# A change to a kernel

A Trainium2 kernel in raw Bass for eight cores. Each change is traced through the code before it is run; then its result is given, and at the end why.

## The inputs

From the reference program:

~~~python
kernel_name = 'mk_sandwich_d1_jaxref_2048_ff61f4'
~~~

The reference program's inputs, by name, type and shape, before any split over the cores:

~~~text
L0_attn_hidden_states: float32 [2, 4096, 2048]
L0_attn_wq: float32 [2048, 2048]
L0_attn_bq: float32 [2048]
L0_attn_wk: float32 [2048, 2048]
L0_attn_bk: float32 [2048]
L0_attn_wv: float32 [2048, 2048]
L0_attn_bv: float32 [2048]
L0_attn_wo: float32 [2048, 2048]
L0_attn_bo: float32 [2048]
L0_ffn_W1: float32 [8192, 2048]
L0_ffn_W2: float32 [2048, 8192]
L0_ffn_W3: float32 [8192, 2048]
~~~

## The kernel

This version passes the check below.

~~~python
import numpy as np
import ml_dtypes
import contextlib
import concourse.bass as bass
import concourse.mybir as mybir
from concourse.bass_utils import run_bass_kernel_spmd
F32 = mybir.dt.float32
BF16 = mybir.dt.bfloat16
AF = mybir.ActivationFunctionType
ALU = mybir.AluOpType
bfloat16 = ml_dtypes.bfloat16
N_CORES = 8
D = 2048
HF = 8192
NH = 16
DH = 128
SB = 4096
SP = 1024
NJ = D // 128
NGH = HF // 128
TAU = SB // 128
NT = SP // 128
NCH = SB // 512
EXP_SHIFT = -12.0
EXP_SCALE = float(1.0 / np.sqrt(DH))
KB = 1024
NX = 6
NSLOT_X = 4
SPILL = NH - 2
PROJ = {}
for _i in range(10):
    _t0 = 3 * _i if _i < 9 else 29
    for _s, (_a, _b) in enumerate(((0, 5), (5, 10), (10, 16))):
        PROJ[_t0 + _s] = (_i, _a, _b)
UP = [(0, 0), (1, 0), ("T", 6), (2, 0), ("T", 7), (0, 1), (1, 1), (2, 1)]
UP += [(g, hh) for g in range(3, NGH) for hh in range(2)]
UNITS = [u for u in UP if u[0] != "T"]
UNIT_AT = {u: n for n, u in enumerate(UNITS)}
TILE_DONE = [max(UNIT_AT[(g, 0)], UNIT_AT[(g, 1)]) + 1 for g in range(NGH)]
def pairs_after(g):
    def below(a, b, o):
        yield a, b, o
        if 2 * o < NGH and (g + 1) % (4 * o) == 0:
            for x in (a, b):
                yield from below(x - 2 * o, x, 2 * o)
    if g % 2 == 1:
        yield from below(g - 1, g, 1)
PAIRS_AT = []
_left = []
for _n, (_g, _hh) in enumerate(UNITS):
    for _d in range(NGH):
        if TILE_DONE[_d] == _n:
            _left += list(pairs_after(_d))
    _take = _left[:3]
    _left = _left[3:]
    PAIRS_AT.append(_take)
LAST_PAIRS = _left + list(pairs_after(NGH - 1))
FINAL = []
for _a, _b, _o in LAST_PAIRS:
    if 2 * _o == NGH:
        FINAL += [_a, _b]
assert len(FINAL) == NGH and sum(map(len, PAIRS_AT)) + len(LAST_PAIRS) == 192
PLACE_AFTER = {}
_place = list(range(NGH))
_spare = NGH
PAIR_PLACES = []
for _a, _b, _o in [p for ps_ in PAIRS_AT for p in ps_] + LAST_PAIRS:
    PAIR_PLACES.append((_place[_a], _place[_b], _spare))
    _place[_b], _spare = _spare, _place[_b]
PLACE = _place
ORDER = [FINAL, FINAL, FINAL, sorted(range(NGH), key=lambda g: PLACE[g])]
FREED = [[n for n, g in enumerate(ORDER[3]) if PLACE[g] // 4 == i and PLACE[g] < 32] for i in range(NT)]
def ln_o(i):
    return 32 if i == 0 else 31 + 2 * i
def ln_y(i):
    return 34 + 2 * i if i < NT - 1 else 47
def ln_f(i):
    return 48 + i
def build_program():
    nc = bass.Bass("TRN2", target_bir_lowering=False)
    x_all = nc.dram_tensor("x_all", [SB, D], F32, kind="ExternalInput").ap()
    wq = nc.dram_tensor("wq", [NH, 128, NJ * 128], F32, kind="ExternalInput").ap()
    wk = nc.dram_tensor("wk", [NH, 128, NJ * 128], F32, kind="ExternalInput").ap()
    wv = nc.dram_tensor("wv", [NH // 2, 128, NJ * 256], F32, kind="ExternalInput").ap()
    wo = nc.dram_tensor("wo", [NH, 128, D], F32, kind="ExternalInput").ap()
    w13 = nc.dram_tensor("w13", [NGH, 128, 2 * NJ * 128], F32, kind="ExternalInput").ap()
    w2 = nc.dram_tensor("w2", [4 * NGH // 4, 128, 4 * 512], F32, kind="ExternalInput").ap()
    bcols = nc.dram_tensor("bcols", [128, 2 * NJ], F32, kind="ExternalInput").ap()
    brows = nc.dram_tensor("brows", [2, D], F32, kind="ExternalInput").ap()
    consts = nc.dram_tensor("consts", [128, 384], BF16, kind="ExternalInput").ap()
    out = nc.dram_tensor("out", [SP, D], F32, kind="ExternalOutput").ap()
    ot_d = nc.dram_tensor("ot_d", [SPILL, 128, SP], BF16).ap()
    y_d = nc.dram_tensor("y_d", [SP, D], F32).ap()
    B0 = 16512
    def at(name, cols, dtype, off):
        return nc.alloc_sbuf_tensor_at(name, [128, cols], dtype, offset=B0 + int(off))
    R = 128 * KB
    ident = at("ident", 128, BF16, R)
    h128 = at("h128", 128, BF16, R + 256)
    ones = at("ones", 128, BF16, R + 512)
    bcol = at("bcol", 2 * NJ, F32, R + 768)
    cst = at("cst", 8, F32, R + 896)
    st = at("st", 12 * 32, F32, R + 928)
    nc.const_aps.register(F32, 0.0, cst[:, 0:1])
    nc.const_aps.register(F32, EXP_SHIFT, cst[:, 1:2])
    R += 3 * KB
    brow = at("brow", D, BF16, R)
    xnT = at("xnT", 16 * SB, BF16, 0)
    WK = [at(f"WK{i}", NJ * 128, BF16, R + (4 + 4 * i) * KB) for i in range(2)]
    WV = at("WV", NJ * 256, BF16, R + 12 * KB)
    WQ = at("WQ", NJ * 128, BF16, R + 20 * KB)
    QT = [at(f"QT{i}", SP, BF16, R + (24 + 2 * i) * KB) for i in range(2)]
    KT = at("KT", SB, BF16, R + 28 * KB)
    V = at("V", TAU * 256, BF16, R + 36 * KB)
    PT = [at(f"PT{i}", SP, BF16, R + (52 + 2 * i) * KB) for i in range(3)]
    ACC = at("ACC", SP, F32, R + 58 * KB)
    HI = at("HI", SP, BF16, R + 62 * KB)
    LO = at("LO", SP, BF16, R + 64 * KB)
    RC = at("RC", 512, F32, R + 66 * KB)
    OF = at("OF", SP, F32, R + 68 * KB)
    OST = [at(f"OST{i}", SP, BF16, R + (72 + 2 * i) * KB) for i in range(2)]
    xin = [at(f"xin{i}", D, BF16, R + (52 + 4 * i) * KB) for i in range(NX)]
    WO = at("WO", NH * D, BF16, 0)
    OT = at("OT", NH * SP, BF16, 64 * KB)
    OY = [at("OY0", D, F32, R + 4 * KB), at("OY1", D, F32, R + 28 * KB), at("OY2", D, F32, R + 68 * KB)]
    XR = at("XR", D, F32, R + 12 * KB)
    YN = [at(f"YN{i}", D, BF16, R + (20 + 4 * i) * KB) for i in range(2)]
    yT = at("yT", NJ * SP, BF16, R + 36 * KB)
    SIL = [at(f"SIL{i}", 512, BF16, i * KB) for i in range(2)]
    HP = [at(f"HP{i}", 512, BF16, (2 + i) * KB) for i in range(2)]
    slots = [4 + 2 * i for i in range(46)] + [131 + 4 + 2 * i for i in range(16)] + [131 + 68 + 2 * i for i in range(4)]
    hid = [at(f"hid{i}", SP, BF16, slots[i] * KB) for i in range(NGH + 1)]
    W13 = [at(f"W13_{i}", 2 * NJ * 128, BF16, (96 + 8 * i) * KB) for i in range(4)]
    W2 = [at(f"W2_{i}", 4 * 512, BF16, (96 + 4 * i) * KB) for i in range(8)]
    FO = at("FO", NT * D, BF16, R + 36 * KB)
    YB = [at(f"YB{i}", D, F32, (4 + 8 * i) * KB) for i in range(NT)]
    psum = [nc.alloc_psum_tensor(f"ps{i}", [128, 512], F32) for i in range(8)]
    def bank(b):
        return psum[b][:, :]
    def st_at(n):
        return 32 * (n % NSLOT_X if n < 48 else NSLOT_X + n - 48)
    stack = contextlib.ExitStack()
    def sem(name):
        return stack.enter_context(nc.semaphore(name))
    with stack:
        s_const = sem("s_const")
        s_set = sem("s_set")
        s_brow = sem("s_brow")
        s_xin = [sem(f"s_xin{i}") for i in range(NX)]
        s_wk = [sem(f"s_wk{i}") for i in range(2)]
        s_wq = sem("s_wq")
        s_wv = sem("s_wv")
        s_dve = sem("s_dve")
        s_eps = sem("s_eps")
        s_sqrt = sem("s_sqrt")
        s_xn = sem("s_xn")
        s_tp = sem("s_tp")
        s_tev = sem("s_tev")
        s_kmm = sem("s_kmm")
        s_qmm = sem("s_qmm")
        s_vmm = sem("s_vmm")
        s_kev = sem("s_kev")
        s_qev = sem("s_qev")
        s_vev = sem("s_vev")
        s_s = sem("s_s")
        s_exp = sem("s_exp")
        s_pv = sem("s_pv")
        s_acc = sem("s_acc")
        s_hilo = sem("s_hilo")
        s_sum = sem("s_sum")
        s_rc = sem("s_rc")
        s_of = sem("s_of")
        s_on = sem("s_on")
        s_ost = [sem(f"s_ost{i}") for i in range(2)]
        s_ot = sem("s_ot")
        s_wo = sem("s_wo")
        s_o = sem("s_o")
        s_oev = sem("s_oev")
        s_nm = sem("s_nm")
        s_n1 = sem("s_n1")
        s_xr = sem("s_xr")
        s_y = sem("s_y")
        s_yst = [sem(f"s_yst{i}") for i in range(3)]
        s_yn = sem("s_yn")
        s_ytp = sem("s_ytp")
        s_ytev = sem("s_ytev")
        s_w13 = [sem(f"s_w13_{i}") for i in range(4)]
        s_w2 = [sem(f"s_w2_{i}") for i in range(8)]
        s_gate = sem("s_gate")
        s_lin = sem("s_lin")
        s_sil = sem("s_sil")
        s_hp = sem("s_hp")
        s_had = sem("s_had")
        s_hev = sem("s_hev")
        s_bf = sem("s_bf")
        s_down = sem("s_down")
        s_fin = sem("s_fin")
        s_feva = sem("s_feva")
        s_fevd = sem("s_fevd")
        s_yb = [sem(f"s_yb{i}") for i in range(NT)]
        s_ybn = sem("s_ybn")
        s_res = sem("s_res")
        s_out = sem("s_out")
        with nc.Block() as block:
            @block.gpsimd
            def _(e):
                def x_tile(n):
                    if n >= NX:
                        e.wait_ge(s_tp, 4 * (n - NX + 1))
                    e.dma_start(out=xin[n % NX][:, :], in_=x_all[n * 128:(n + 1) * 128, :]).then_inc(s_xin[n % NX], 16)
                def key_weights(h):
                    if h >= 2:
                        e.wait_ge(s_kmm, 8 * (h - 1))
                    e.dma_start(out=WK[h % 2][:, :], in_=wk[h]).then_inc(s_wk[h % 2], 16)
                def query_weights(h):
                    if h >= 1:
                        e.wait_ge(s_qmm, 2 * h)
                    e.dma_start(out=WQ[:, :], in_=wq[h]).then_inc(s_wq, 16)
                def value_weights(p):
                    if p >= 1:
                        e.wait_ge(s_vmm, 16 * p)
                    e.dma_start(out=WV[:, :], in_=wv[p]).then_inc(s_wv, 16)
                x_tile(0)
                x_tile(1)
                value_weights(0)
                x_tile(2)
                x_tile(3)
                key_weights(0)
                e.dma_start(out=brow[:, :], in_=brows[0:1, :].partition_broadcast(128)).then_inc(s_brow, 16)
                query_weights(0)
                for n in range(4, TAU):
                    x_tile(n)
                key_weights(1)
                query_weights(1)
                for h in range(NH - 2):
                    key_weights(h + 2)
                    if h % 2 == 0:
                        value_weights(h // 2 + 1)
                    query_weights(h + 2)
                for h in range(NH):
                    e.wait_ge(s_kmm, 8 * (NH - 1) + h // 4 + 1)
                    e.dma_start(out=WO[:, h * D:(h + 1) * D], in_=wo[h]).then_inc(s_wo, 16)
                e.wait_ge(s_vev, 8 * 16)
                e.dma_start(out=brow[:, :], in_=brows[1:2, :].partition_broadcast(128)).then_inc(s_brow, 16)
                for g in range(NGH):
                    if g < 4:
                        e.wait_ge(s_kmm, 8 * (NH - 1) + 7 + g // 2)
                    else:
                        e.wait_ge(s_lin, TILE_DONE[g - 4])
                    e.dma_start(out=W13[g % 4][:, :], in_=w13[g]).then_inc(s_w13[g % 4], 16)
                for k in range(4 * NGH // 4):
                    if k < 8:
                        e.wait_ge(s_lin, TILE_DONE[NGH - 4 + k // 2])
                    elif k % 16 == 7:
                        e.wait_ge(s_fin, NT * (k // 16))
                    else:
                        e.wait_ge(s_down, 15 * ((k - 8) // 16) + (k - 8) % 16 + 1)
                    e.dma_start(out=W2[k % 8][:, :], in_=w2[k]).then_inc(s_w2[k % 8], 16)
            @block.sync
            def _(e):
                e.dma_start(out=ident[:, :], in_=consts[:, 0:128]).then_inc(s_const, 16)
                e.dma_start(out=h128[:, :], in_=consts[:, 128:256]).then_inc(s_const, 16)
                e.dma_start(out=ones[:, :], in_=consts[:, 256:384]).then_inc(s_const, 16)
                e.dma_start(out=bcol[:, :], in_=bcols).then_inc(s_const, 16)
                for h in range(SPILL):
                    e.wait_ge(s_on, 2 * (h + 1))
                    e.dma_start(out=ot_d[h], in_=OST[h % 2][:, :]).then_inc(s_ost[h % 2], 16)
                e.wait_ge(s_kmm, 8 * (NH - 1) + 6)
                e.wait_ge(s_ost[0], 16 * (SPILL // 2))
                e.wait_ge(s_ost[1], 16 * (SPILL // 2))
                for h in range(SPILL):
                    e.dma_start(out=OT[:, h * SP:(h + 1) * SP], in_=ot_d[h]).then_inc(s_ot, 16)
                for i in range(NT):
                    if i == 0:
                        e.wait_ge(s_vmm, 8 * 16)
                    else:
                        e.wait_ge(s_y, i)
                    e.dma_start(out=XR[:, :], in_=x_all[i * 128:(i + 1) * 128, :]).then_inc(s_xr, 16)
                    if i > 0:
                        e.dma_start(out=y_d[(i - 1) * 128:i * 128, :], in_=OY[(i - 1) % 3][:, :]).then_inc(s_yst[(i - 1) % 3], 16)
                e.wait_ge(s_y, NT)
                e.dma_start(out=y_d[(NT - 1) * 128:NT * 128, :], in_=OY[(NT - 1) % 3][:, :]).then_inc(s_yst[(NT - 1) % 3], 16)
                for j in range(3):
                    e.wait_ge(s_yst[j], 16 * len(range(j, NT, 3)))
                for i in range(NT):
                    e.wait_ge(s_down, 45 + max(FREED[i]) // 4 + 1)
                    e.dma_start(out=YB[i][:, :], in_=y_d[i * 128:(i + 1) * 128, :]).then_inc(s_yb[i], 16)
                for i in range(NT):
                    e.wait_ge(s_res, i + 1)
                    e.dma_start(out=out[i * 128:(i + 1) * 128, :], in_=YB[i][:, :]).then_inc(s_out, 16)
                e.wait_ge(s_out, 16 * NT)
            @block.tensor
            def _(e):
                def chunk(c, kj):
                    return xnT[:, (c * NJ + kj) * 512:(c * NJ + kj + 1) * 512]
                def keys(h, c, b, a=0, z=NJ):
                    for kj in range(a, z):
                        last = e.matmul(bank(b), WK[h % 2][:, kj * 128:(kj + 1) * 128], chunk(c, kj),
                                        start=(kj == 0), stop=(kj == NJ - 1))
                    if z == NJ:
                        last.then_inc(s_kmm, 1)
                def queries(h, c, b, a=0, z=NJ):
                    for kj in range(a, z):
                        last = e.matmul(bank(b), WQ[:, kj * 128:(kj + 1) * 128], chunk(c, kj),
                                        start=(kj == 0), stop=(kj == NJ - 1))
                    if z == NJ:
                        last.then_inc(s_qmm, 1)
                def values(t, b):
                    for kj in range(NJ):
                        last = e.matmul(bank(b)[:, (t % 2) * 256:(t % 2 + 1) * 256],
                                        chunk(t // 4, kj)[:, (t % 4) * 128:(t % 4 + 1) * 128],
                                        WV[:, kj * 256:(kj + 1) * 256], start=(kj == 0), stop=(kj == NJ - 1))
                    if t % 2 == 1:
                        last.then_inc(s_vmm, 1)
                def four(b, src, s):
                    for u in range(4):
                        last = e.matmul(bank(b)[:, u * 128:(u + 1) * 128], src[:, u * 128:(u + 1) * 128], ident[:, :],
                                        start=(u == 0), stop=(u == 3))
                    last.then_inc(s, 1)
                def first_values(t):
                    if t == 0:
                        e.wait_ge(s_wv, 16)
                    e.wait_ge(s_tev, 4 * (t + 1))
                    if t % 2 == 0 and t >= 4:
                        e.wait_ge(s_vev, t // 2 - 1)
                    values(t, 4 + (t // 2) % 2)
                def first_keys(c):
                    if c == 0:
                        e.wait_ge(s_wk[0], 16)
                        e.wait_ge(s_wq, 16)
                    else:
                        e.wait_ge(s_kev, c)
                    keys(0, c, 6)
                    if c < 2:
                        if c == 1:
                            e.wait_ge(s_qev, 1)
                        queries(0, c, 7)
                e.wait_ge(s_const, 16 * 4)
                for n in range(TAU):
                    e.wait_ge(s_xn, n + 1)
                    for jb in range(4):
                        if n > 0:
                            e.wait_ge(s_tev, 4 * (n - 1) + jb + 1)
                        four(jb, xin[n % NX][:, jb * 512:(jb + 1) * 512], s_tp)
                    if n > 0:
                        first_values(n - 1)
                        if n % 4 == 0:
                            first_keys(n // 4 - 1)
                first_values(TAU - 1)
                first_keys(NCH - 1)
                def scores(h, t):
                    for hh in range(2):
                        m = 2 * (h * TAU + t) + hh
                        if t == 0:
                            e.wait_ge(s_qev, 2 * h + hh + 1)
                        if t % 4 == 0 and hh == 0:
                            e.wait_ge(s_kev, 8 * h + t // 4 + 1)
                        if m >= 3:
                            e.wait_ge(s_exp, m - 2)
                        e.matmul(bank(m % 3), KT[:, t * 128:(t + 1) * 128], QT[h % 2][:, hh * 512:(hh + 1) * 512],
                                 start=True, stop=True).then_inc(s_s, 1)
                def sums(h, hh):
                    e.wait_ge(s_hilo, h + 1)
                    if h > 0 or hh > 0:
                        e.wait_ge(s_rc, 8 * h + 4 * hh)
                    e.matmul(bank(3), ones[:, :], HI[:, hh * 512:(hh + 1) * 512], start=True, stop=False)
                    e.matmul(bank(3), ones[:, :], LO[:, hh * 512:(hh + 1) * 512], start=False, stop=True).then_inc(s_sum, 1)
                def project(h, t):
                    i, a, z = PROJ[t]
                    odd = (h - 1) % 2
                    b = 6 if odd else 6 + i % 2
                    if a == 0:
                        if i == 0:
                            e.wait_ge(s_wq, 16 * (h + 1))
                            e.wait_ge(s_kev, 8 * h - 1 if odd else 8 * h)
                        elif i == 1 and not odd:
                            e.wait_ge(s_vev, 8 * h + 8)
                            e.wait_ge(s_qev, 2 * h)
                        else:
                            back = i - 1 if odd else i - 2
                            if back < 2:
                                e.wait_ge(s_qev, 2 * h + back + 1)
                            else:
                                e.wait_ge(s_kev, 8 * h + back - 1)
                        if i == 2:
                            e.wait_ge(s_wk[h % 2], 16 * (h // 2 + 1))
                    if i < 2:
                        queries(h, i, b, a, z)
                    else:
                        keys(h, i - 2, b, a, z)
                def next_values(p, t):
                    if t == 0:
                        e.wait_ge(s_wv, 16 * (p + 1))
                        e.wait_ge(s_kev, 16 * p)
                    elif t % 2 == 0:
                        e.wait_ge(s_vev, 16 * p + t // 2)
                    values(t, 7)
                def accumulate(h, t):
                    n = h * TAU + t
                    if t % 2 == 0:
                        e.wait_ge(s_vev, 16 * (h // 2) + t // 2 + 1)
                    for hh in range(2):
                        e.wait_ge(s_exp, 2 * n + hh + 1)
                        if t == 0 and h > 0:
                            e.wait_ge(s_of, 2 * (h - 1) + hh + 1)
                        last = e.matmul(bank(4 + hh), V[:, t * 256 + (h % 2) * 128:t * 256 + (h % 2 + 1) * 128],
                                        PT[n % 3][:, hh * 512:(hh + 1) * 512], start=(t == 0), stop=(t == TAU - 1))
                    last.then_inc(s_pv, 1)
                e.wait_ge(s_tev, 4 * TAU)
                e.wait_ge(s_vev, 16)
                scores(0, 0)
                for h in range(NH):
                    for t in range(TAU):
                        if t + 1 < TAU:
                            scores(h, t + 1)
                        elif h + 1 < NH:
                            scores(h + 1, 0)
                        if h > 0 and t in (1, 6):
                            sums(h - 1, t // 6)
                        if h + 1 < NH and t in PROJ:
                            project(h + 1, t)
                        accumulate(h, t)
                        if h % 2 == 1 and h + 1 < NH:
                            next_values((h + 1) // 2, t)
                def project_out(i, dc, b, h0, h1):
                    for h in range(h0, h1):
                        last = e.matmul(bank(b), OT[:, h * SP + i * 128:h * SP + (i + 1) * 128],
                                        WO[:, h * D + dc * 512:h * D + (dc + 1) * 512], start=(h == 0), stop=(h == NH - 1))
                    if h1 == NH:
                        last.then_inc(s_o, 1)
                def turn(i):
                    e.wait_ge(s_yn, i + 1)
                    for jb in range(4):
                        q = 4 * i + jb
                        if q >= 2:
                            e.wait_ge(s_ytev, q - 1)
                        four(6 + q % 2, YN[i % 2][:, jb * 512:(jb + 1) * 512], s_ytp)
                FIRST = (0, 1, 2, 6)
                e.wait_ge(s_exp, 2 * NH * TAU)
                e.wait_ge(s_kev, 8 * NH)
                e.wait_ge(s_wo, 16 * NH)
                e.wait_ge(s_ot, 16 * SPILL)
                e.wait_ge(s_on, 2 * (NH - 1))
                for dc in range(4):
                    project_out(0, dc, FIRST[dc], 0, NH - 1)
                    if dc == 0:
                        sums(NH - 1, 0)
                    elif dc == 2:
                        sums(NH - 1, 1)
                e.wait_ge(s_on, 2 * NH)
                for dc in range(4):
                    project_out(0, dc, FIRST[dc], NH - 1, NH)
                for i in range(1, NT):
                    for dc in range(4):
                        k = 4 * (i - 1) + dc
                        if k < 3:
                            e.wait_ge(s_oev, k + 1)
                        elif k == 3:
                            e.wait_ge(s_rc, 8 * NH)
                        elif k < 6:
                            e.wait_ge(s_of, 2 * NH)
                        else:
                            e.wait_ge(s_oev, 4 + k - 5)
                        project_out(i, dc, k % 6, 0, NH)
                    if i >= 2:
                        if i == 2:
                            e.wait_ge(s_oev, 4)
                        turn(i - 2)
                def hadamard(n):
                    e.wait_ge(s_hp, n + 1)
                    if n >= 2:
                        e.wait_ge(s_hev, n - 1)
                    e.matmul(bank(4 + n % 2), h128[:, :], HP[n % 2][:, :], start=True, stop=True).then_inc(s_had, 1)
                e.wait_ge(s_oev, 4 * NT - 1)
                n = 0
                for g, hh in UP:
                    if g == "T":
                        turn(hh)
                        continue
                    e.wait_ge(s_w13[g % 4], 16 * (g // 4 + 1))
                    if hh == 0 and g == 0:
                        e.wait_ge(s_ytev, 16)
                    if hh == 1 and g == 0:
                        e.wait_ge(s_ytev, 32)
                    if n == 1:
                        e.wait_ge(s_oev, 4 * NT)
                    for w, s in ((0, s_gate), (1, s_lin)):
                        if n >= 2:
                            e.wait_ge(s_sil if w == 0 else s_hp, n - 1)
                        for kj in range(NJ):
                            last = e.matmul(bank(2 * w + n % 2), W13[g % 4][:, (w * NJ + kj) * 128:(w * NJ + kj + 1) * 128],
                                            yT[:, kj * SP + hh * 512:kj * SP + (hh + 1) * 512],
                                            start=(kj == 0), stop=(kj == NJ - 1))
                        last.then_inc(s, 1)
                    if n > 0:
                        hadamard(n - 1)
                    n += 1
                hadamard(n - 1)
                for c in range(4):
                    for j, g in enumerate(ORDER[c]):
                        k = c * 16 + j // 4
                        if j % 4 == 0:
                            e.wait_ge(s_w2[k % 8], 16 * (k // 8 + 1))
                        if c == 0:
                            e.wait_ge(s_bf, j // 2 + 1)
                            if j == 0:
                                e.wait_ge(s_sil, len(UNITS))
                                e.wait_ge(s_hp, len(UNITS))
                                e.wait_ge(s_hev, len(UNITS))
                        for i in range(NT):
                            if c > 0 and j == 0:
                                e.wait_ge(s_fevd if i % 2 == 0 else s_feva, 4 * (c - 1) + i // 2 + 1)
                            last = e.matmul(bank(i), hid[PLACE[g]][:, i * 128:(i + 1) * 128],
                                            W2[k % 8][:, (j % 4) * 512:(j % 4 + 1) * 512], start=(j == 0), stop=(j == NGH - 1))
                            if j == NGH - 1:
                                last.then_inc(s_fin, 1)
                        if j % 4 == 3 and j < NGH - 1:
                            last.then_inc(s_down, 1)
            @block.scalar
            def _(e):
                def root(n):
                    b = st_at(n)
                    e.wait_ge(s_eps, n + 1)
                    e.activation(st[:, b + 27:b + 28], st[:, b + 26:b + 27], AF.Sqrt).then_inc(s_sqrt, 1)
                def key_out(h, c, b):
                    e.wait_ge(s_kmm, 8 * h + c + 1)
                    e.activation(KT[:, c * 512:(c + 1) * 512], bank(b), AF.Identity,
                                 bias=bcol[:, NJ + h:NJ + h + 1]).then_inc(s_kev, 1)
                def query_out(h, c, b):
                    e.wait_ge(s_qmm, 2 * h + c + 1)
                    e.activation(QT[h % 2][:, c * 512:(c + 1) * 512], bank(b), AF.Identity,
                                 bias=bcol[:, h:h + 1]).then_inc(s_qev, 1)
                e.wait_ge(s_set, 2)
                e.wait_ge(s_const, 16 * 4)
                for n in range(TAU + 1):
                    if n < TAU:
                        root(n)
                    if n > 0:
                        m = n - 1
                        c, tt = divmod(m, 4)
                        xc = xnT[:, c * NJ * 512:(c + 1) * NJ * 512].rearrange("p (j n) -> p j n", n=512)
                        for jb in range(4):
                            e.wait_ge(s_tp, 4 * m + jb + 1)
                            e.activation(xc[:, 4 * jb:4 * jb + 4, tt * 128:(tt + 1) * 128],
                                         bank(jb).rearrange("p (j n) -> p j n", n=128), AF.Copy).then_inc(s_tev, 1)
                        if m % 4 == 0 and m > 0:
                            key_out(0, m // 4 - 1, 6)
                            if m // 4 <= 2:
                                query_out(0, m // 4 - 1, 7)
                key_out(0, NCH - 1, 6)
                def exps(h, t):
                    n = h * TAU + t
                    if n >= 3:
                        e.wait_ge(s_pv, n - 2)
                        k, r = divmod(n - 3, TAU)
                        e.wait_ge(s_acc, (TAU - 1) * k + max(r, 1))
                    for hh in range(2):
                        e.wait_ge(s_s, 2 * n + hh + 1)
                        e.activation(PT[n % 3][:, hh * 512:(hh + 1) * 512], bank((2 * n + hh) % 3), AF.Exp,
                                     bias=EXP_SHIFT, scale=EXP_SCALE).then_inc(s_exp, 1)
                exps(0, 0)
                for h in range(NH):
                    for t in range(TAU):
                        if t + 1 < TAU:
                            exps(h, t + 1)
                        elif h + 1 < NH:
                            exps(h + 1, 0)
                        if h + 1 < NH and t in PROJ and PROJ[t][2] == NJ:
                            i = PROJ[t][0]
                            b = 6 if h % 2 else 6 + i % 2
                            if i < 2:
                                query_out(h + 1, i, b)
                            else:
                                key_out(h + 1, i - 2, b)
                    e.wait_ge(s_pv, TAU * (h + 1))
                    if h > 0:
                        e.wait_ge(s_on, 2 * h)
                    for hh in range(2):
                        e.activation(OF[:, hh * 512:(hh + 1) * 512], bank(4 + hh), AF.Copy).then_inc(s_of, 1)
                def first_norm(i):
                    b = st_at(ln_o(i))
                    e.wait_ge(s_nm, ln_o(i) - 31)
                    e.activation(OY[i % 3][:, :], OY[i % 3][:, :], AF.Identity,
                                 bias=st[:, b + 29:b + 30], scale=st[:, b + 28:b + 29]).then_inc(s_n1, 1)
                def second_norm(i):
                    b = st_at(ln_y(i))
                    e.wait_ge(s_nm, ln_y(i) - 31)
                    if i >= 2:
                        e.wait_ge(s_ytp, 4 * (i - 1))
                    e.activation(YN[i % 2][:, :], OY[i % 3][:, :], AF.Identity,
                                 bias=st[:, b + 29:b + 30], scale=st[:, b + 28:b + 29]).then_inc(s_yn, 1)
                def turned(i):
                    y3 = yT[:, :].rearrange("p (j n) -> p j n", n=SP)
                    for jb in range(4):
                        q = 4 * i + jb
                        e.wait_ge(s_ytp, q + 1)
                        e.activation(y3[:, 4 * jb:4 * jb + 4, i * 128:(i + 1) * 128],
                                     bank(6 + q % 2).rearrange("p (j n) -> p j n", n=128), AF.Copy).then_inc(s_ytev, 1)
                for i in range(NT):
                    root(ln_o(i))
                    first_norm(i)
                    if i > 0:
                        root(ln_y(i - 1))
                        second_norm(i - 1)
                    if i >= 2:
                        turned(i - 2)
                root(ln_y(NT - 1))
                second_norm(NT - 1)
                def hadamard_out(n):
                    g, hh = UNITS[n]
                    e.wait_ge(s_had, n + 1)
                    if g == 44 and hh == 0:
                        for j in range(3):
                            e.wait_ge(s_yst[j], 16 * len(range(j, NT, 3)))
                    e.activation(hid[g][:, hh * 512:(hh + 1) * 512], bank(4 + n % 2), AF.Copy).then_inc(s_hev, 1)
                n = 0
                for g, hh in UP:
                    if g == "T":
                        turned(hh)
                        continue
                    e.wait_ge(s_gate, n + 1)
                    if n >= 2:
                        e.wait_ge(s_hp, n - 1)
                    e.activation(SIL[n % 2][:, :], bank(n % 2), AF.Silu).then_inc(s_sil, 1)
                    if n > 0:
                        hadamard_out(n - 1)
                    n += 1
                hadamard_out(n - 1)
                for c in range(3):
                    for i in range(1, NT, 2):
                        e.wait_ge(s_fin, NT * c + i + 1)
                        e.activation(FO[:, i * D + c * 512:i * D + (c + 1) * 512], bank(i), AF.Copy).then_inc(s_feva, 1)
                def shift(i):
                    b = st_at(ln_f(i))
                    e.wait_ge(s_yb[i], 16)
                    e.wait_ge(s_nm, ln_f(i) - 31)
                    e.activation(YB[i][:, :], YB[i][:, :], AF.Identity, bias=st[:, b + 29:b + 30]).then_inc(s_ybn, 1)
                for i in range(NT):
                    root(ln_f(i))
                    if i > 0:
                        shift(i - 1)
                shift(NT - 1)
            @block.vector
            def _(e):
                count = [0]
                def ordered(inst):
                    inst.then_inc(s_dve, 1)
                    count[0] += 1
                    e.wait_ge(s_dve, count[0])
                def part(n, i, src):
                    b = st_at(n)
                    return e.bn_stats(st[:, b + i * 6:b + (i + 1) * 6], src)
                def spread(n, last):
                    b = st_at(n)
                    ordered(last)
                    ordered(e.bn_aggr(st[:, b + 24:b + 26], st[:, b:b + 24]))
                    e.tensor_scalar_add(st[:, b + 26:b + 27], st[:, b + 25:b + 26], 1e-5).then_inc(s_eps, 1)
                def rstd(n):
                    b = st_at(n)
                    e.wait_ge(s_sqrt, n + 1)
                    ordered(e.reciprocal(st[:, b + 28:b + 29], st[:, b + 27:b + 28]))
                def shift_of(n):
                    b = st_at(n)
                    e.tensor_scalar(st[:, b + 29:b + 30], st[:, b + 24:b + 25], st[:, b + 28:b + 29], -1.0,
                                    ALU.mult, ALU.mult).then_inc(s_nm, 1)
                brow3 = brow[:, :].unsqueeze(1)
                def value_out(p, j, b):
                    e.wait_ge(s_vmm, 16 * p + j + 1)
                    e.tensor_tensor(V[:, j * 512:(j + 1) * 512].rearrange("p (t n) -> p t n", n=256),
                                    bank(b).rearrange("p (t n) -> p t n", n=256),
                                    brow3[:, :, p * 256:(p + 1) * 256].broadcast_to([128, 2, 256]),
                                    ALU.add).then_inc(s_vev, 1)
                e.memset(cst[:, 0:1], 0.0).then_inc(s_set, 1)
                e.memset(cst[:, 1:2], EXP_SHIFT).then_inc(s_set, 1)
                for n in range(TAU + 1):
                    if n < TAU:
                        e.wait_ge(s_xin[n % NX], 16 * (n // NX + 1))
                        for i in range(4):
                            last = part(n, i, xin[n % NX][:, i * 512:(i + 1) * 512])
                        spread(n, last)
                    if n % 2 == 0 and n >= 4:
                        if n == 4:
                            e.wait_ge(s_brow, 16)
                        value_out(0, n // 2 - 2, 4 + (n // 2 - 2) % 2)
                    if n > 0:
                        m = n - 1
                        b = st_at(m)
                        rstd(m)
                        e.tensor_scalar(xin[m % NX][:, :], xin[m % NX][:, :], st[:, b + 24:b + 25], st[:, b + 28:b + 29],
                                        ALU.subtract, ALU.mult).then_inc(s_xn, 1)
                value_out(0, 15, 5)
                for h in range(NH + 1):
                    for t in range(TAU):
                        n = h * TAU + t + 1
                        if h < NH and t + 1 < TAU:
                            e.wait_ge(s_exp, 2 * n + 2)
                            if t > 0:
                                e.wait_ge(s_acc, (TAU - 1) * h + t)
                            elif h > 0:
                                e.wait_ge(s_hilo, h)
                            e.tensor_tensor(ACC[:, :], PT[(n - 1) % 3][:, :] if t == 0 else ACC[:, :], PT[n % 3][:, :],
                                            ALU.add).then_inc(s_acc, 1)
                        if h < NH - 1 and h % 2 == 1 and t % 2 == 1:
                            value_out((h + 1) // 2, t // 2, 7)
                        if h > 0 and t in (1, 2, 3, 4, 7, 8, 9, 10):
                            k, u = h - 1, t - 1 if t < 5 else t - 3
                            e.wait_ge(s_sum, 2 * k + u // 4 + 1)
                            if u % 4 == 0 and k + u > 0:
                                e.wait_ge(s_on, 2 * k + u // 4)
                            c0 = (u % 4) * 128
                            e.reciprocal(RC[:, c0:c0 + 128], bank(3)[:, c0:c0 + 128]).then_inc(s_rc, 1)
                            if u % 4 == 3:
                                hh = u // 4
                                e.wait_ge(s_rc, 8 * k + u + 1)
                                e.wait_ge(s_of, 2 * k + hh + 1)
                                if k < SPILL:
                                    if k >= 2:
                                        e.wait_ge(s_ost[k % 2], 16 * (k // 2))
                                    dst = OST[k % 2][:, hh * 512:(hh + 1) * 512]
                                else:
                                    e.wait_ge(s_kmm, 8 * NH)
                                    dst = OT[:, k * SP + hh * 512:k * SP + (hh + 1) * 512]
                                e.tensor_tensor(dst, OF[:, hh * 512:(hh + 1) * 512], RC[:, :], ALU.mult).then_inc(s_on, 1)
                        if h == NH and t == 10:
                            break
                    if h < NH:
                        e.wait_ge(s_acc, (TAU - 1) * (h + 1))
                        if h > 0:
                            e.wait_ge(s_sum, 2 * h)
                        ordered(e.tensor_copy(HI[:, :], ACC[:, :]))
                        e.tensor_tensor(LO[:, :], ACC[:, :], HI[:, :], ALU.subtract).then_inc(s_hilo, 1)
                FIRST = (0, 1, 2, 6)
                e.wait_ge(s_brow, 32)
                def rows_out(i):
                    if i >= 3:
                        e.wait_ge(s_yst[i % 3], 16 * (i // 3))
                        e.wait_ge(s_yn, i - 2)
                    if i == 2:
                        e.wait_ge(s_ost[0], 16 * (SPILL // 2))
                        e.wait_ge(s_ost[1], 16 * (SPILL // 2))
                    for dc in range(4):
                        b = FIRST[dc] if i == 0 else (4 * (i - 1) + dc) % 6
                        e.wait_ge(s_o, 4 * i + dc + 1)
                        dst = OY[i % 3][:, dc * 512:(dc + 1) * 512]
                        e.tensor_tensor(dst, bank(b), brow[:, dc * 512:(dc + 1) * 512], ALU.add).then_inc(s_oev, 1)
                        e.wait_ge(s_oev, 4 * i + dc + 1)
                        last = part(ln_o(i), dc, dst)
                    spread(ln_o(i), last)
                def residual(i):
                    e.wait_ge(s_n1, i + 1)
                    e.wait_ge(s_xr, 16 * (i + 1))
                    e.tensor_tensor(OY[i % 3][:, :], OY[i % 3][:, :], XR[:, :], ALU.add).then_inc(s_y, 1)
                    e.wait_ge(s_y, i + 1)
                    for dc in range(4):
                        last = part(ln_y(i), dc, OY[i % 3][:, dc * 512:(dc + 1) * 512])
                    spread(ln_y(i), last)
                    rstd(ln_y(i))
                    shift_of(ln_y(i))
                for i in range(NT):
                    rows_out(i)
                    rstd(ln_o(i))
                    shift_of(ln_o(i))
                    if i > 0:
                        residual(i - 1)
                residual(NT - 1)
                done = [0]
                def butterfly():
                    a, b, s = (hid[x][:, :] for x in PAIR_PLACES[done[0]])
                    done[0] += 1
                    e.tensor_sub(s, a, b)
                    return e.tensor_add(a, a, b)
                for n, (g, hh) in enumerate(UNITS):
                    e.wait_ge(s_sil, n + 1)
                    e.wait_ge(s_lin, n + 1)
                    if n >= 2:
                        e.wait_ge(s_had, n - 1)
                    e.tensor_tensor(HP[n % 2][:, :], SIL[n % 2][:, :], bank(2 + n % 2), ALU.mult).then_inc(s_hp, 1)
                    if PAIRS_AT[n]:
                        e.wait_ge(s_hev, n)
                    for _ in PAIRS_AT[n]:
                        ordered(butterfly())
                e.wait_ge(s_hev, len(UNITS))
                full = 0
                for a, b, o in LAST_PAIRS:
                    if full:
                        e.wait_ge(s_bf, full)
                    last = butterfly()
                    if 2 * o == NGH:
                        last.then_inc(s_bf, 1)
                        full += 1
                    else:
                        ordered(last)
                def result(i):
                    rstd(ln_f(i))
                    shift_of(ln_f(i))
                    b = st_at(ln_f(i))
                    e.wait_ge(s_ybn, i + 1)
                    e.scalar_tensor_tensor(YB[i][:, 0:1536], FO[:, i * D:i * D + 1536], st[:, b + 28:b + 29],
                                           YB[i][:, 0:1536], ALU.mult, ALU.add)
                    e.scalar_tensor_tensor(YB[i][:, 1536:2048], bank(i), st[:, b + 28:b + 29], YB[i][:, 1536:2048],
                                           ALU.mult, ALU.add).then_inc(s_res, 1)
                for c in range(3):
                    for i in range(0, NT, 2):
                        e.wait_ge(s_fin, NT * c + i + 1)
                        e.tensor_copy(FO[:, i * D + c * 512:i * D + (c + 1) * 512], bank(i)).then_inc(s_fevd, 1)
                    for i in range(NT):
                        e.wait_ge(s_fevd if i % 2 == 0 else s_feva, 4 * c + i // 2 + 1)
                        part(ln_f(i), c, FO[:, i * D + c * 512:i * D + (c + 1) * 512])
                for i in range(NT):
                    e.wait_ge(s_fin, NT * 3 + i + 1)
                    spread(ln_f(i), part(ln_f(i), 3, bank(i)))
                    if i > 0:
                        result(i - 1)
                result(NT - 1)
    return nc
def _hadamard(n):
    M = np.array([[1.0]], dtype=np.float64)
    while M.shape[0] < n:
        M = np.block([[M, M], [M, -M]])
    return M
def kernel(L0_attn_hidden_states, L0_attn_wq, L0_attn_bq, L0_attn_wk,
           L0_attn_bk, L0_attn_wv, L0_attn_bv, L0_attn_wo, L0_attn_bo,
           L0_ffn_W1, L0_ffn_W2, L0_ffn_W3):
    x = np.asarray(L0_attn_hidden_states, dtype=np.float32)
    B, S, _ = x.shape
    def f32(a):
        return np.asarray(a, dtype=np.float32)
    def by_columns(a, n):
        return np.ascontiguousarray(f32(a).reshape(-1, n, a.shape[1] // 128, 128).transpose(0, 3, 2, 1)).reshape(
            a.shape[0] // n, 128, -1)
    h128 = (_hadamard(128) / np.sqrt(HF)).astype(np.float32)
    w2 = f32(L0_ffn_W2).reshape(4, 512, NGH, 128).transpose(0, 2, 3, 1)
    w2 = np.stack([w2[c][ORDER[c]] for c in range(4)]).reshape(4 * NGH // 4, 4, 128, 512).transpose(0, 2, 1, 3)
    shared = {
        "wq": by_columns(L0_attn_wq, 128), "wk": by_columns(L0_attn_wk, 128), "wv": by_columns(L0_attn_wv, 256),
        "wo": np.ascontiguousarray(f32(L0_attn_wo).T).reshape(NH, 128, D),
        "w13": np.ascontiguousarray(np.concatenate([by_columns(L0_ffn_W1, 128), by_columns(L0_ffn_W3, 128)], axis=2)),
        "w2": np.ascontiguousarray(w2).reshape(4 * NGH // 4, 128, 4 * 512),
        "bcols": np.ascontiguousarray(np.concatenate(
            [f32(L0_attn_bq).reshape(NJ, 128).T, f32(L0_attn_bk).reshape(NJ, 128).T], axis=1)),
        "brows": np.ascontiguousarray(np.stack([f32(L0_attn_bv), f32(L0_attn_bo)])),
        "consts": np.concatenate([np.eye(128, dtype=np.float32), h128, np.ones((128, 128), np.float32)],
                                 axis=1).astype(bfloat16),
    }
    nc = build_program()
    xr = x.reshape(-1, D)
    in_maps = []
    for core in range(N_CORES):
        xb = xr[(core // 4) * SB:(core // 4 + 1) * SB]
        q = core % 4
        x_perm = np.concatenate([xb[q * SP:(q + 1) * SP]] + [xb[g * SP:(g + 1) * SP] for g in range(4) if g != q], axis=0)
        in_maps.append({"x_all": np.ascontiguousarray(x_perm), **shared})
    res = run_bass_kernel_spmd(nc, in_maps, core_ids=list(range(N_CORES)))
    parts = [np.asarray(res.results[i]["out"]) for i in range(N_CORES)]
    return np.concatenate(parts, axis=0).reshape(B, S, D).astype(np.float32)
~~~

## The check

Each version is built for the chip and then run in the instruction-level simulator with its race detector on. The run must end, and the outputs must be finite and agree with the reference within bounds. A version can fail by a data race, a semaphore race, a deadlock, NaN or inf, wrong values, a read of memory that it has not written, or a refusal by the build. The simulator fills memory that was never written with NaN and refuses most reads of bytes that still belong to an earlier tile.

## Change 1, to the kernel above

~~~diff
--- before.py
+++ after.py
@@ -27,11 +27,21 @@
 NX = 6
 NSLOT_X = 4
 SPILL = NH - 2
-PROJ = {}
-for _i in range(10):
-    _t0 = 3 * _i if _i < 9 else 29
-    for _s, (_a, _b) in enumerate(((0, 5), (5, 10), (10, 16))):
-        PROJ[_t0 + _s] = (_i, _a, _b)
+def woven(groups, starts, end):
+    table = {}
+    for n, (g, t0) in enumerate(zip(groups, starts)):
+        t1 = starts[n + 1] if n + 1 < len(starts) else end
+        cuts = [NJ * k // (t1 - t0) for k in range(t1 - t0 + 1)]
+        for k in range(t1 - t0):
+            table[t0 + k] = (n, *g, cuts[k], cuts[k + 1])
+    return table
+PROJ = []
+for _h in range(1, NH - 1):
+    PROJ.append(woven([("q", _h, 0), ("q", _h, 1)] + [("k", _h, c) for c in range(NCH)],
+                      [3 * i for i in range(9)] + [29], TAU))
+PROJ.append(woven([("k", NH - 1, c) for c in range(5)] + [("q", NH - 1, 0), ("q", NH - 1, 1)],
+                  [0, 4, 9, 13, 18, 22, 27], TAU))
+PROJ.append(woven([("k", NH - 1, c) for c in range(5, NCH)], [0, 6, 12], 18))
 UP = [(0, 0), (1, 0), ("T", 6), (2, 0), ("T", 7), (0, 1), (1, 1), (2, 1)]
 UP += [(g, hh) for g in range(3, NGH) for hh in range(2)]
 UNITS = [u for u in UP if u[0] != "T"]
@@ -120,8 +130,8 @@
     OF = at("OF", SP, F32, R + 68 * KB)
     OST = [at(f"OST{i}", SP, BF16, R + (72 + 2 * i) * KB) for i in range(2)]
     xin = [at(f"xin{i}", D, BF16, R + (52 + 4 * i) * KB) for i in range(NX)]
-    WO = at("WO", NH * D, BF16, 0)
-    OT = at("OT", NH * SP, BF16, 64 * KB)
+    OT = at("OT", NH * SP, BF16, 0)
+    WO = at("WO", NH * D, BF16, 32 * KB)
     OY = [at("OY0", D, F32, R + 4 * KB), at("OY1", D, F32, R + 28 * KB), at("OY2", D, F32, R + 68 * KB)]
     XR = at("XR", D, F32, R + 12 * KB)
     YN = [at(f"YN{i}", D, BF16, R + (20 + 4 * i) * KB) for i in range(2)]
@@ -238,7 +248,7 @@
                         value_weights(h // 2 + 1)
                     query_weights(h + 2)
                 for h in range(NH):
-                    e.wait_ge(s_kmm, 8 * (NH - 1) + h // 4 + 1)
+                    e.wait_ge(s_kmm, 8 * (NH - 1) + h // 4 + 3)
                     e.dma_start(out=WO[:, h * D:(h + 1) * D], in_=wo[h]).then_inc(s_wo, 16)
                 e.wait_ge(s_vev, 8 * 16)
                 e.dma_start(out=brow[:, :], in_=brows[1:2, :].partition_broadcast(128)).then_inc(s_brow, 16)
@@ -265,7 +275,7 @@
                 for h in range(SPILL):
                     e.wait_ge(s_on, 2 * (h + 1))
                     e.dma_start(out=ot_d[h], in_=OST[h % 2][:, :]).then_inc(s_ost[h % 2], 16)
-                e.wait_ge(s_kmm, 8 * (NH - 1) + 6)
+                e.wait_ge(s_kmm, 8 * (NH - 1) + 2)
                 e.wait_ge(s_ost[0], 16 * (SPILL // 2))
                 e.wait_ge(s_ost[1], 16 * (SPILL // 2))
                 for h in range(SPILL):
@@ -365,33 +375,35 @@
                         e.wait_ge(s_rc, 8 * h + 4 * hh)
                     e.matmul(bank(3), ones[:, :], HI[:, hh * 512:(hh + 1) * 512], start=True, stop=False)
                     e.matmul(bank(3), ones[:, :], LO[:, hh * 512:(hh + 1) * 512], start=False, stop=True).then_inc(s_sum, 1)
-                def project(h, t):
-                    i, a, z = PROJ[t]
-                    odd = (h - 1) % 2
-                    b = 6 if odd else 6 + i % 2
+                def out_of_bank(kind, h, c):
+                    if kind == "q":
+                        e.wait_ge(s_qev, 2 * h + c + 1)
+                    else:
+                        e.wait_ge(s_kev, 8 * h + c + 1)
+                held = {6: ("k", 0, NCH - 1), 7: ("q", 0, 1)}
+                def project(at, t):
+                    n, kind, h, c, a, z = PROJ[at][t]
+                    b = 6 if at % 2 else 6 + n % 2
                     if a == 0:
-                        if i == 0:
+                        kb, hb, cb = held[b]
+                        if kb == "v":
+                            e.wait_ge(s_vev, 16 * hb + cb + 1)
+                        else:
+                            out_of_bank(kb, hb, cb)
+                        held[b] = (kind, h, c)
+                        if kind == "q" and c == 0:
                             e.wait_ge(s_wq, 16 * (h + 1))
-                            e.wait_ge(s_kev, 8 * h - 1 if odd else 8 * h)
-                        elif i == 1 and not odd:
-                            e.wait_ge(s_vev, 8 * h + 8)
-                            e.wait_ge(s_qev, 2 * h)
-                        else:
-                            back = i - 1 if odd else i - 2
-                            if back < 2:
-                                e.wait_ge(s_qev, 2 * h + back + 1)
-                            else:
-                                e.wait_ge(s_kev, 8 * h + back - 1)
-                        if i == 2:
+                        if kind == "k" and c == 0:
                             e.wait_ge(s_wk[h % 2], 16 * (h // 2 + 1))
-                    if i < 2:
-                        queries(h, i, b, a, z)
+                    if kind == "q":
+                        queries(h, c, b, a, z)
                     else:
-                        keys(h, i - 2, b, a, z)
+                        keys(h, c, b, a, z)
                 def next_values(p, t):
                     if t == 0:
                         e.wait_ge(s_wv, 16 * (p + 1))
-                        e.wait_ge(s_kev, 16 * p)
+                        out_of_bank(*held[7])
+                        held[7] = ("v", p, 15)
                     elif t % 2 == 0:
                         e.wait_ge(s_vev, 16 * p + t // 2)
                     values(t, 7)
@@ -417,8 +429,8 @@
                             scores(h + 1, 0)
                         if h > 0 and t in (1, 6):
                             sums(h - 1, t // 6)
-                        if h + 1 < NH and t in PROJ:
-                            project(h + 1, t)
+                        if t in PROJ[h]:
+                            project(h, t)
                         accumulate(h, t)
                         if h % 2 == 1 and h + 1 < NH:
                             next_values((h + 1) // 2, t)
@@ -565,13 +577,13 @@
                             exps(h, t + 1)
                         elif h + 1 < NH:
                             exps(h + 1, 0)
-                        if h + 1 < NH and t in PROJ and PROJ[t][2] == NJ:
-                            i = PROJ[t][0]
-                            b = 6 if h % 2 else 6 + i % 2
-                            if i < 2:
-                                query_out(h + 1, i, b)
+                        if t in PROJ[h] and PROJ[h][t][5] == NJ:
+                            n, kind, hp, c = PROJ[h][t][:4]
+                            b = 6 if h % 2 else 6 + n % 2
+                            if kind == "q":
+                                query_out(hp, c, b)
                             else:
-                                key_out(h + 1, i - 2, b)
+                                key_out(hp, c, b)
                     e.wait_ge(s_pv, TAU * (h + 1))
                     if h > 0:
                         e.wait_ge(s_on, 2 * h)
@@ -597,13 +609,13 @@
                         e.activation(y3[:, 4 * jb:4 * jb + 4, i * 128:(i + 1) * 128],
                                      bank(6 + q % 2).rearrange("p (j n) -> p j n", n=128), AF.Copy).then_inc(s_ytev, 1)
                 for i in range(NT):
+                    if i >= 2:
+                        turned(i - 2)
                     root(ln_o(i))
                     first_norm(i)
                     if i > 0:
                         root(ln_y(i - 1))
                         second_norm(i - 1)
-                    if i >= 2:
-                        turned(i - 2)
                 root(ln_y(NT - 1))
                 second_norm(NT - 1)
                 def hadamard_out(n):
@@ -718,7 +730,7 @@
                                         e.wait_ge(s_ost[k % 2], 16 * (k // 2))
                                     dst = OST[k % 2][:, hh * 512:(hh + 1) * 512]
                                 else:
-                                    e.wait_ge(s_kmm, 8 * NH)
+                                    e.wait_ge(s_kmm, 8 * (NH - 1) + 2)
                                     dst = OT[:, k * SP + hh * 512:k * SP + (hh + 1) * 512]
                                 e.tensor_tensor(dst, OF[:, hh * 512:(hh + 1) * 512], RC[:, :], ALU.mult).then_inc(s_on, 1)
                         if h == NH and t == 10:
~~~

### Trace

1. The hunks, in order.
   - `PROJ` becomes a list of 16 tables built by `woven`, holding (n, kind, head, chunk, a, z) per t.
   - `OT` moves to bytes 0 to 32 KB and `WO` to 32 to 96 KB, both over `xnT`.
   - The WO loads wait on `s_kmm` at `+ h // 4 + 3` instead of `+ 1`.
   - The OT reload on sync waits on `s_kmm` at `8 * (NH - 1) + 2` instead of `+ 6`.
   - On the PE, `project` and `next_values` take their bank waits from the `held` table for banks 6 and 7.
   - The PE loop calls `project(h, t)` for every h, and ACT evacuates with the same indices.
   - ACT runs `turned(i - 2)` before `root(ln_o(i))`.
   - The DVE write of OT for heads 14 and 15 waits on `s_kmm` 122 instead of 128.

2. Tables. `range(1, NH - 1)` gives heads 1 to 14 at indices 0 to 13.
   - These have ten groups with starts 0, 3, ..., 24, 29. The cuts are 0, 5, 10, 16, except for group 8, which spreads over t = 24 to 28 with cuts 0, 3, 6, 9, 12, 16.
   - Index 14 is head 15: k0 at 0-3, k1 at 4-8, k2 at 9-12, k3 at 13-17, k4 at 18-21, q0 at 22-26 and q1 at 27-31.
   - Index 15 is k5 at 0-5, k6 at 6-11 and k7 at 12-17.
   - The 16 entries match `PROJ[h]` for h = 0 to 15, so there is no index error.

3. Does the `held` table free each bank?
   - At at=0, bank 6 waits for `s_kev` 8 and bank 7 for `s_qev` 2. The values in bank 7 come only later, at h=1.
   - At at=1, bank 6 last held (k,1,6), so the wait is `s_kev` 15, the old `8 * h - 1`. `next_values(1, 0)` finds (k,1,7) in bank 7 and waits for 16.
   - At at=2, bank 7 holds ("v",1,15) and waits for `s_vev` 32.
   - At at=14, bank 6 holds (k,14,7) and bank 7 holds ("v",7,15), giving 128.
   - At at=15, which is odd, everything uses bank 6, first waiting for (q,15,1), i.e. `s_qev` 32.
   - ACT computes b by the same rule. The bank waits hold.

4. Is KT overwritten under its readers? `key_out(15, c)` waits for a matmul that the PE issues after the scores of head 14.
   - k0 ends at t=3, after scores(14, 4); chunk 0 needs scores up to 3.
   - k1 ends at 8, after scores 9, with 7 needed. k4 ends at 21, after scores 22, with 19 needed.
   - k5 to k7 follow all of head 14, and scores(15, 20) waits for `s_kev` 126.
   - The Trainium skill's TensorE page states that MATMULs complete in program order, so `s_kmm` covers those reads. KT is safe.

5. Which xnT reads remain when OT is loaded? Each xnT chunk is 16 × 512 × 2 bytes = 16 KB, so OT's 32 KB covers chunks 0 and 1.
   - Sync runs `e.wait_ge(s_kmm, 8 * (NH - 1) + 2)`. Heads 0 to 14 give 120 increments, so 122 means k0 and k1 of head 15 are complete, at h=14, t=8.
   - Next come both `s_ost` waits at 112, satisfied once head 13's spill store lands. DVE makes its `s_on` 28 at h=14, t=10, from `sums(13, 1)`, which the PE issues at t=6.
   - Sync then issues 14 loads into `OT[:, h * SP:(h + 1) * SP]`, bytes 0 to 28 KB.

6. Do the queries of head 15 read those bytes? `queries(h, c, ...)` uses `chunk(c, kj)`: q0 reads chunk 0 (0-16 KB) and q1 reads chunk 1 (16-32 KB). At index 14 they run at t = 22 to 26 and 27 to 31, after k0 to k4.
   - Sync's waits contain nothing on `s_qmm`. The PE waits for `s_wq` 256 and a bank release at t=22; `s_ot` is waited on only before `project_out`.
   - The OT DMAs and the q0 matmuls are therefore unordered in both directions. In the previous table the queries preceded the keys of their head, so an `s_kmm` count covered them; here that no longer holds.
   - On the expected timing the loads start around t=11, so q0 would read bytes that the load has replaced or is replacing.

7. Are the WO loads hit too? Head group h // 4 covers chunk 2 + h // 4, and the wait of 123 + h // 4 means that chunk's key matmuls are done. Queries touch only chunks 0 and 1, and all values finish in h=13. WO closes.

8. The DVE write for k=14 goes to 28-32 KB of chunk 1. It waits for `s_sum` from `sums(14, 0)`, issued by the PE at h=15, t=1, after q1 in program order. That write is ordered by `s_sum`, so the lower `s_kmm` count does no harm there.

9. Can scores(15, 0) start? At h=14, t=31 the loop first calls `scores(h + 1, 0)`, and only then `project(h, t)`.
   - With t == 0 and hh = 1, scores waits for `s_qev` 2 × 15 + 1 + 1 = 32.
   - The 32nd increment needs q1 of head 15. Its last piece has cuts[4] = 12 to 16 and is issued by `project(14, 31)`, behind that wait on the same PE queue. ACT's `query_out` needs `s_qmm` 32, which only that piece gives.
   - The PE stops there on every schedule. In regular tables the group ending at t=31 is k7, which scores(h+1, 0) does not need.

10. ACT's reordered `turned(i - 2)` waits for `s_ytp` from `turn(i - 2)`, which follows `project_out(i)` on the PE. At i=2 the latest bank waits are `s_oev` 4 + 7 - 5 = 6 and, before turn, 4. DVE's rows_out(0) and rows_out(1) supply them from roots ACT has already done. The same spacing holds for i=7. No cycle appears.

11. Two faults stand. The PE cycle of step 9 is certain, but it is reached at h=14, t=31. The unordered OT load and query reads of step 6 lie earlier in the run: the loads are released near t=11 and q0 reads chunk 0 at t=22, with the race detector active. The forecast is a data race on the bytes shared by OT and xnT, met before the hang that would otherwise end the run.

Verdict before the run: it fails with a data race (chance of passing: 2 in 100).

### Result

The version read memory that it had not written, or went out of bounds.

~~~text
RuntimeError: Attempt to read data for sbuf tensor xnT_50 (id: 13) accessed memory that's potentially conflicting with
  - OT_75 (line 106, 
~~~

## Trying a fix

Step 6 found this fault: the refused read is of xnT_50, and the conflicting owner is OT_75; the message is cut after it. Queries of head 15 must precede the keys that s_kmm 122 counts. Placing them first also removes step 9's blockage.

~~~diff
--- before.py
+++ after.py
@@ -40,5 +40,5 @@
     PROJ.append(woven([("q", _h, 0), ("q", _h, 1)] + [("k", _h, c) for c in range(NCH)],
                       [3 * i for i in range(9)] + [29], TAU))
-PROJ.append(woven([("k", NH - 1, c) for c in range(5)] + [("q", NH - 1, 0), ("q", NH - 1, 1)],
+PROJ.append(woven([("q", NH - 1, 0), ("q", NH - 1, 1)] + [("k", NH - 1, c) for c in range(5)],
                   [0, 4, 9, 13, 18, 22, 27], TAU))
 PROJ.append(woven([("k", NH - 1, c) for c in range(5, NCH)], [0, 6, 12], 18))
~~~

With q0 and q1 ending at t=3 and t=8, s_kmm 122 at t=17 follows every read of chunks 0 and 1, and scores(15, 0) finds s_qev 32 and s_kev 121 reachable. The new risk is an early KT write or a bank mix-up: k0 to k4 end at 12, 17, 21, 26 and 31, after their head 14 scores, and index 15 reuses bank 6 only after s_kev 125. Both close, so only an unseen fault elsewhere remains. Chance of passing: 92 in 100.

The patched version passed the check.

The run confirms that the patched version ends and passes; it was not run on a chip. The new order cures the fault and also removes step 9's cycle, though no run tested that part alone. "must precede" overstates: a sync wait for `s_qmm` 32 would order the loads too, leaving the cycle to mend. The reload now opens after t=17, not near t=11. The split of keys and the new layout stay.

## Why change 1 failed

A count frees bytes only if it is ordered after their last reader. The keys' count stands in for the queries only while the queries are issued first, because it rises in the PE's program order. In the passing kernel that order held, and `OT` moreover lay over chunks 4 and 5, which no query reads, so count 126, reached with the keys of chunk 5, sufficed. A chip (not run) could be harmed too: nothing keeps the matmuls from projecting head 15's queries from attention outputs, before the cycle of step 9 stops the PE there as well.

The trace in hindsight. Step 11 went wrong: "The forecast is a data race on the bytes shared by OT and xnT". Steps 5 and 6 had the right pair, but step 11 assumed that the race report comes first. The simulator also refuses a read through one tensor of bytes that belong to another: the check names the case of an earlier tile, and the message shows it for a read of `xnT` against `OT`. Step 6 itself placed the loads near t=11 and q0 at t=22, which means a read through the old name `xnT` after `OT` has taken the bytes. The result was such a refusal, and the two rules should have been weighed against each other.

Step 8 also misstates a range: the write for k=14 covers 28 to 30 KB, and 30 to 32 KB is k=15; its ordering argument stands.

The cycle of step 9 is real in the code, but the refusal ended the run before it showed. The patched version lacks it: q1 ends at t=8 of h=14, so `s_qev` 32 no longer depends on a piece queued behind `scores(15, 0)`.

To carry over. When projections are reordered and a buffer is laid over their input, check that the count gating the overwrite is ordered after the last reader of each chunk that the buffer covers. If the overwrite is expected before a read through the old name, weigh the simulator's refusal of that read against a race report.
